# RWKV-style mixing layer followed by expert-choice mixture of sixteen experts

A Trainium2 kernel in raw Bass, and a series of changes to it. Each change is traced through the code, then its result is given.

The kernel normalises 4096 tokens, runs a time-mix and a channel-mix block over eight sequences, then routes `CAP` tokens to each of sixteen experts. Each engine has its own instruction stream, and hand-overs between engines go through named semaphores, raised on the producer's side and awaited by the consumer. In the expert loop the pool gathers token rows through `idx_g`, the tensor engine runs `fc1_pair` and `fc2_pair` with operands split into high and low parts, the scalar engine applies `Gelu`, and the vector engine forms the gated rows `yg[k]` in `result`. The pool's `scatter` then adds those rows into `out` by indirect DMA, with `idx_s` holding the row numbers. Buffers `xe`, `yg`, `idx_g`, `idx_s` and the PSUM pair `(R_, O_)` alternate between two slots, indexed by `k`.

## The inputs

The reference program's inputs, by name, type and shape:

~~~text
L0_attn_x: float32 [8, 512, 256]
L0_attn_ln1_g: float32 [256]
L0_attn_ln1_b: float32 [256]
L0_attn_ln2_g: float32 [256]
L0_attn_ln2_b: float32 [256]
L0_attn_att_time_mix: float32 [1, 1, 256]
L0_attn_att_combined_mix: float32 [1, 1, 256]
L0_attn_time_decay: float32 [256]
L0_attn_time_first: float32 [256]
L0_attn_Wk: float32 [256, 256]
L0_attn_Wv: float32 [256, 256]
L0_attn_Wr: float32 [256, 256]
L0_attn_Wo: float32 [256, 256]
L0_attn_ffn_time_mix: float32 [1, 1, 256]
L0_attn_ffn_combined_mix: float32 [1, 1, 256]
L0_attn_Fk: float32 [1024, 256]
L0_attn_Fv: float32 [256, 1024]
L0_attn_Fr: float32 [256, 256]
L0_ffn_norm_weight: float32 [256]
L0_ffn_router_weight: float32 [16, 256]
L0_ffn_router_bias: float32 [16]
L0_ffn_fc1_weight: float32 [16, 1024, 256]
L0_ffn_fc1_bias: float32 [16, 1024]
L0_ffn_fc2_weight: float32 [16, 256, 1024]
L0_ffn_fc2_bias: float32 [16, 256]
~~~

## The kernel

This version passes the check below. Parts that the changes do not touch are left out, as marked.

~~~python
import numpy as np
import concourse.bass as bass
from concourse import mybir
from contextlib import ExitStack
F32, F32R, BF16, I32 = mybir.dt.float32, mybir.dt.float32r, mybir.dt.bfloat16, mybir.dt.int32
U32 = mybir.dt.uint32
ALU, ACT, AX = mybir.AluOpType, mybir.ActivationFunctionType, mybir.AxisListType
P = 128
NSEQ, T, C = 8, 512, 256
N = NSEQ * T
CC = C // P
TT = T // P
NT = N // P
H = 4 * C
HF = H // P
E, F, CAP = 16, 1024, N // 16
FF = F // P
HALVES = CAP // P
SEG = P // E
ROW = C + E
EPS = 1e-5
K_CLAMP = 60.0
MAG_BITS = 31
STEPS = 5
DVE_PASS = 39
(LN1_G, LN1_B, LN2_G, LN2_B, TM1, CM1, TM2, CM2, DECAY, FIRST, NORM_W) = range(11)
IDENT, BLOCK, TRI = 0, P, 2 * P
IOTA16 = 3 * P
PCOL = IOTA16 + 16
TILE = PCOL + 1
DIAG = TILE + NT
NCONST = DIAG + 8
def build(nc, x, params, w_proj, w_fk, w_fv, router_w, router_b, fc1, fc1_b, fc2, fc2_b, const, bits_i, bits_f, out):
    rows = nc.dram_tensor("token_rows", (N, ROW), F32).ap()
    logit_rows = nc.dram_tensor("logit_rows", (NSEQ, E, T), F32).ap()
    index_rows = nc.dram_tensor("index_rows", (E, CAP), F32).ap()
    ctx = ExitStack()
    with ctx:
        def sb(name, shape, dt=F32):
            return ctx.enter_context(nc.sbuf_tensor(name, shape, dt))
        def sem(name):
            return ctx.enter_context(nc.semaphore(name))
# ... lines 43 to 60 left out
        cnt = sb("cnt", [P, 2])
        idx = sb("idx", [P, 2 * E], U32)
        stat = sb("stat", [P, 10, NT])
        st = sb("st", [P, NT, 6])
# ... lines 65 to 69 left out
        ROUNDED = 22528
        rounded = sb("rounded", [P, ROUNDED], F32R)
        taken = [0]
        def round_take(n):
            taken[0] += n
            assert taken[0] <= ROUNDED, taken[0]
            return rounded[:, taken[0] - n:taken[0]]
# ... lines 77 to 88 left out
        ARENA = 17200
        arena = sb("arena", [P, ARENA])
        at = [0]
        def take(n):
            at[0] += n
            assert at[0] <= ARENA, at[0]
            return arena[:, at[0] - n:at[0]]
        x1p = [take(CC * (T + 2)).rearrange("p (c t) -> p c t", c=CC) for _ in range(2)]
        def chunks():
            return take(CC * T).rearrange("p (c t) -> p c t", c=CC)
# ... lines 99 to 114 left out
        ones = take(T)
        lt, ex, pt, pm, mt = (take(NT * E) for _ in range(5))
        ph_i, pl_i = (take(NT * E).bitcast(I32) for _ in range(2))
        ph, pl = (take(NT * E // 2).bitcast(BF16) for _ in range(2))
# ... lines 119 to 139 left out
        idx_g = sb("idx_g", [P, 2, HALVES], U32)
        idx_s = sb("idx_s", [P, 2, HALVES], U32)
        ps = [ctx.enter_context(nc.psum_tensor(f"pair{i}", [P, 2, T], F32)) for i in range(4)]
        K_, V_, R_, O_ = ps
        const_in, proj_in, fk_in, fv_in, router_in, b1_in = (sem(n) for n in (
            "const_in", "proj_in", "fk_in", "fv_in", "router_in", "b1_in"))
        x_in = [sem(f"x_in{g}") for g in range(4)]
        dve_done, act_done = sem("dve_done"), sem("act_done")
        zero_done, var_ready, rstd_ready, var2_ready, rstd2_ready = (sem(n) for n in (
            "zero_done", "var_ready", "rstd_ready", "var2_ready", "rstd2_ready"))
        arena_b, mixing_ready = sem("arena_b"), sem("mixing_ready")
        z_ready, zT_psum, zT_ready = sem("z_ready"), sem("zT_psum"), sem("zT_ready")
        lg_psum, lg_ready = sem("lg_psum"), sem("lg_ready")
        z_stored = [sem("z_stored0"), sem("z_stored1")]
        lg_stored = [sem("lg_stored0"), sem("lg_stored1")]
        xsel_in = sem("xsel_in")
        x1_ready, u1_ready, xm1_ready, u1_used = sem("x1_ready"), sem("u1_ready"), sem("xm1_ready"), sem("u1_used")
        k_done, r_done, v_done = sem("k_done"), sem("r_done"), sem("v_done")
        ek_ready, th_ready, v_used, th_used = sem("ek_ready"), sem("th_ready"), sem("v_used"), sem("th_used")
        y_ready, wo_done, x2_ready, x2tok = sem("y_ready"), sem("wo_done"), sem("x2_ready"), sem("x2tok")
        v2_ready, r2_ready, ln2_ready = sem("v2_ready"), sem("r2_ready"), sem("ln2_ready")
        z2_ready, z2T_done, u2_ready, xm2_ready = sem("z2_ready"), sem("z2T_done"), sem("u2_ready"), sem("xm2_ready")
        fr_done, thf_ready, fk_done, relu_done, hh_ready = (sem(n) for n in (
            "fr_done", "thf_ready", "fk_done", "relu_done", "hh_ready"))
        hl_ready, h_used = sem("hl_ready"), sem("h_used")
        clamp_ready = sem("clamp_ready")
        x3_ready, rwn_ready = sem("x3_ready"), sem("rwn_ready")
        x4_ready, x4tok, out_ready = sem("x4_ready"), sem("x4tok"), sem("out_ready")
        xres_in, out_stored = sem("xres_in"), sem("out_stored")
        cnt_ready, total_done = sem("cnt_ready"), sem("total_done")
        tok_psum, exp_ready, gates_ready, gates_stored = (sem(n) for n in (
            "tok_psum", "exp_ready", "gates_ready", "gates_stored"))
        sub_ready = sem("sub_ready")
        tail_cnt, tail_psum, onehots_ready, ids_psum = (sem(n) for n in (
            "tail_cnt", "tail_psum", "onehots_ready", "ids_psum"))
        ids_ready, ids_stored, idr_in, idT_psum, idx_ready = (sem(n) for n in (
            "ids_ready", "ids_stored", "idr_in", "idT_psum", "idx_ready"))
        w1_in, w2_in, b2_in = ([sem(f"{n}_in{i}") for i in range(2)] for n in ("w1", "w2", "b2"))
        idx_g_early, idx_g_ready, idx_s_ready = sem("idx_g_early"), sem("idx_g_ready"), sem("idx_s_ready")
        rows_in = [sem("rows_in0"), sem("rows_in1")]
        w1h_ready, w1l_ready, w2h_ready, w2l_ready = (sem(n) for n in ("w1h_ready", "w1l_ready", "w2h_ready", "w2l_ready"))
        xeT_psum, xeT_ready, xeh_ready, xel_ready = (sem(n) for n in ("xeT_psum", "xeT_ready", "xeh_ready", "xel_ready"))
        fc1_done, gelu_done, heh_ready, hel_ready, fc2_done, ye_ready, yg_ready = (sem(n) for n in (
            "fc1_done", "gelu_done", "heh_ready", "hel_ready", "fc2_done", "ye_ready", "yg_ready"))
        added = sem("added")
        def product3(o, wh, wl, xh, xl, start, stop):
            nc.tensor.matmul(o, wh, xh, start=start, stop=False)
            nc.tensor.matmul(o, wh, xl, start=False, stop=False)
            return nc.tensor.matmul(o, wl, xh, start=False, stop=stop)
        class Chain:
            def __init__(self, eng, s, per_round=()):
                self.eng, self.s, self.base, self.n = eng, s, 0, 0
                self.per_round = list(per_round)
            def step(self, ins):
                self.n += 1
                return ins.then_inc(self.s, 1)
            def join(self, behind=0):
                self.eng.wait_ge(self.s, self.base + (self.n - behind))
            def link(self, ins):
                self.step(ins)
                self.join()
                return ins
            def begin(self):
                self.start, self.base, self.n = self.base + self.n, 0, 0
                self.per, self.i = self.per_round.pop(0), 0
            def round(self, i):
                assert self.i == 0 or self.n == self.per, (self.n, self.per)
                self.base, self.n, self.i = self.start + i * self.per, 0, 1
            def end(self, rounds):
                assert self.n == self.per, (self.n, self.per)
                self.base, self.n = self.start + rounds * self.per, 0
        def after(eng, signal, value):
            if not (isinstance(value, int) and value <= 0):
                eng.wait_ge(signal, value)
        def tell(eng, ins, signal, value):
            ins.then_inc(signal, 1)
            eng.wait_ge(signal, value)
        def passes(eng, chain, body):
            chain.begin()
            with eng.Fori(0, (NSEQ - 2) // 2) as j:
                for k in range(2):
                    chain.round(2 * j + k)
                    body(1 + 2 * j + k, (1 + k) % 2)
            chain.round(NSEQ - 2)
            body(NSEQ - 1, (NSEQ - 1) % 2)
        def pairs(eng, chain, n, body):
# ... lines 226 to 233 left out
            chain.end(n)
        def first_of(i):
            return isinstance(i, int) and i == 0
        def last_of(i, n):
            return isinstance(i, int) and i == n - 1
        def experts(eng, body):
            body(0, 0)
            with eng.Fori(0, (E - 2) // 2) as j:
                for k in range(2):
                    body(1 + 2 * j + k, (1 + k) % 2)
            body(E - 1, (E - 1) % 2)
        block = ctx.enter_context(nc.Block())
        @block.sync
        def _(sp):
# ... lines 248 to 274 left out
            with sp.Fori(0, NSEQ - 1) as b:
                sp.wait_ge(out_ready, b + 1)
                sp.dma_start(out_b[bass.ds(b, 1), :, :, :].rearrange("b p j c -> (b p) j c"), obuf).then_inc(out_stored, 16)
                sp.wait_ge(out_stored, 16 * (b + 1))
                sp.dma_start(xres, x_b[bass.ds(b + 1, 1), :, :, :].rearrange("b p j c -> (b p) j c")).then_inc(xres_in, 16)
            sp.wait_ge(out_ready, NSEQ)
            sp.dma_start(out_b[NSEQ - 1], obuf).then_inc(out_stored, 16)
            sp.wait_ge(u1_ready, NSEQ)
            sp.dma_start(w1[0], fc1[0]).then_inc(w1_in[0], 16)
            sp.dma_start(w2[0], fc2[0]).then_inc(w2_in[0], 16)
            sp.wait_ge(out_stored, 16 * NSEQ)
            sp.wait_ge(gates_ready, 1)
            gate_rows = rows.rearrange("(s q p) r -> p q s r", s=SEG, p=P)
# ... lines 288 to 302 left out
            with sp.Fori(1, E // 2) as j:
                for k in range(2):
# ... lines 305 to 308 left out
                    sp.dma_start(w2[k], fc2[bass.ds(e, 1), :, :, :].rearrange("e p f d -> (e p) f d")).then_inc(w2_in[k], 16)
                    sp.wait_ge(ye_ready, e - 1)
                    sp.dma_start(b2[k], fc2_b[bass.ds(e, 1), :].to_broadcast([P, C])).then_inc(b2_in[k], 16)
        @block.gpsimd
        def _(pool):
            G = nc.gpsimd
            pool.wait_ge(zero_done, 1)
            pool.wait_ge(var_ready, 1)
            G.tensor_tensor(stat[:, 4, :], stat[:, 3, :], negh[:, :], ALU.pow).then_inc(rstd_ready, 1)
            pool.wait_ge(var2_ready, 1)
            G.tensor_tensor(stat[:, 6, :], stat[:, 5, :], negh[:, :], ALU.pow).then_inc(rstd2_ready, 1)
            def rstd2(b):
                pool.wait_ge(v2_ready, b + 1)
                G.tensor_tensor(sm[:, 5, :], sm[:, 4, :], negh[:, 0:TT], ALU.pow).then_inc(r2_ready, 1)
            def hidden_low(b):
                for f in range(HF):
                    pool.wait_ge(hh_ready, b * HF + f + 1)
                    G.tensor_tensor(h_l[f % 3], h32[f % 2][:, :], h_h[f % 3].bitcast(F32), ALU.subtract).then_inc(hl_ready, 1)
            rstd2(0)
            with pool.Fori(1, NSEQ) as b:
                hidden_low(b - 1)
                rstd2(b)
            hidden_low(NSEQ - 1)
            pool.wait_ge(gates_stored, 16 * TT)
            pool.wait_ge(idx_ready, 1)
            pool.wait_ge(out_stored, 16 * NSEQ)
            def gather(e, k):
                early = isinstance(e, int) and e < 2
                after(pool, xel_ready, 0 if early else e - 1)
                G.tensor_copy(idx_g[:, k, :], idx[:, bass.ds(2 * e, 2)]).then_inc(idx_g_early if early else idx_g_ready, 1)
                pool.wait_ge(idx_ready, 1)
                pool.wait_ge(*((idx_g_early, e + 1) if early else (idx_g_ready, e - 1)))
                for h in range(HALVES):
                    G.indirect_dma_start(out=xe[k][:, h, :], out_offset=None, in_=rows,
                                         in_offset=bass.IndirectOffsetOnAxis(ap=idx_g[:, k, h:h + 1], axis=0)).then_inc(rows_in[k], 16)
            def scatter(e, k):
                pool.wait_ge(yg_ready, e + 1)
                after(pool, added, 2 * 16 * e)
                G.tensor_copy(idx_s[:, k, :], idx[:, bass.ds(2 * e, 2)]).then_inc(idx_s_ready, 1)
                pool.wait_ge(idx_ready, 1)
                pool.wait_ge(idx_s_ready, e + 2)
                for h in range(HALVES):
                    G.indirect_dma_start(out=out, out_offset=bass.IndirectOffsetOnAxis(ap=idx_s[:, k, h:h + 1], axis=0),
                                         in_=yg[k][:, h, :], in_offset=None, compute_op=ALU.add).then_inc(added, 16)
            def w1_low(e, k):
                pool.wait_ge(w1h_ready, e + 1)
                G.tensor_tensor(w1_l[k], w1[k], w1_h[k].bitcast(F32), ALU.subtract).then_inc(w1l_ready, 1)
            def slot(e, k):
                if not last_of(e, E):
                    gather(e + 1, 1 - k)
                    w1_low(e + 1, 1 - k)
                if not first_of(e):
                    scatter(e - 1, 1 - k)
            G.tensor_copy(idx_s[:, 0, :], idx[:, 0:2]).then_inc(idx_s_ready, 1)
            gather(0, 0)
            w1_low(0, 0)
            experts(pool, slot)
            scatter(E - 1, 1)
            pool.wait_ge(added, 2 * 16 * E)
        @block.scalar
        def _(act):
            ch = Chain(act, act_done, [0, 2])
            A = nc.scalar
            act.wait_ge(const_in, 32)
            ch.link(A.activation(decay[:, :], prm[:, DECAY, :], ACT.Exp))
            ch.link(A.activation(decay[:, :], decay[:, :], ACT.Exp, scale=-1.0))
            A.activation(first[:, :], prm[:, FIRST, :], ACT.Exp).then_inc(mixing_ready, 1)
            act.wait_ge(router_in, 64)
            def stage_a(b, k, early):
                pair = (K_, V_)[k]
                act.wait_ge(zT_psum, b + 1)
                A.activation(zT_c[:, :, bass.ds(b * T, T)], pair[:, :, :], ACT.Copy).then_inc(zT_ready, 1)
                act.wait_ge(lg_psum, b + 1)
                if not early:
                    act.wait_ge(lg_stored[k], 8 * (b - k))
                A.activation(lgs[k], R_[0:E, k, :], ACT.Identity, bias=rb[:, 0:1]).then_inc(lg_ready, 1)
            pairs(act, ch, NSEQ, stage_a)
            def mix_in(b, k):
                for c in range(CC):
                    ch.step(A.activation(x1p[k][:, c, 1:T + 1], zT_c[:, c, bass.ds(b * T, T)], ACT.Identity,
                                         scale=prm[:, LN1_G, c:c + 1], bias=prm[:, LN1_B, c:c + 1]))
                ch.join()
                for c in range(CC):
                    last = A.activation(u[:, c, :], x1p[k][:, c, 1:T + 1], ACT.Copy, scale=prm[:, TM1, c:c + 1])
                last.then_inc(u1_ready, 1)
            def attention(b):
                act.wait_ge(clamp_ready, b + 1)
                A.activation(ek, ek, ACT.Exp).then_inc(ek_ready, 1)
                act.wait_ge(r_done, b + 1)
                after(act, y_ready, b)
                A.activation(th, R_[:, :, :], ACT.Tanh, scale=0.5).then_inc(th_ready, 1)
            def ffn(b):
                act.wait_ge(fr_done, b + 1)
                A.activation(thf, R_[:, :, :], ACT.Tanh, scale=0.5).then_inc(thf_ready, 1)
                for f in range(HF + 1):
                    if f < HF:
                        if f >= 2:
                            act.wait_ge(hh_ready, b * HF + f - 1)
                        act.wait_ge(fk_done, b * HF + f + 1)
                        A.activation(hr[f % 2][:, :], K_[:, f % 2, :], ACT.Relu).then_inc(relu_done, 1)
                    if f > 0:
                        act.wait_ge(relu_done, b * HF + f)
                        g = f - 1
                        if g >= 2:
                            act.wait_ge(hl_ready, b * HF + g - 1)
                        if g >= 3:
                            act.wait_ge(h_used, b * HF + g - 2)
                        A.activation(h32[g % 2][:, :], hr[g % 2][:, :], ACT.Square)
                        A.activation(h_h[g % 3], hr[g % 2][:, :], ACT.Square).then_inc(hh_ready, 1)
            def norm2(b):
                act.wait_ge(ln2_ready, b + 1)
                after(act, z2T_done, b)
                for j in range(TT):
                    last = A.activation(z2[:, j, :], K_[:, j // 2, (j % 2) * C:(j % 2 + 1) * C], ACT.Identity,
                                        scale=sm[:, 5, j:j + 1], bias=sm[:, 6, j:j + 1])
                last.then_inc(z2_ready, 1)
                act.wait_ge(z2T_done, b + 1)
                after(act, x4_ready, b)
                for c in range(CC):
                    last = A.activation(x3p[:, c, 1:T + 1], V_[:, c, :], ACT.Identity,
                                        scale=prm[:, LN2_G, c:c + 1], bias=prm[:, LN2_B, c:c + 1])
                last.then_inc(x3_ready, 1)
                act.wait_ge(x3_ready, b + 1)
                after(act, xm2_ready, b)
                for c in range(CC):
                    last = A.activation(u[:, c, :], x3p[:, c, 1:T + 1], ACT.Copy, scale=prm[:, TM2, c:c + 1])
                last.then_inc(u2_ready, 1)
            act.wait_ge(arena_b, 1)
            mix_in(0, 0)
            attention(0)
            mix_in(1, 1)
            norm2(0)
            def one(b, k):
                attention(b)
                last_one = isinstance(b, int)
                if not last_one:
                    act.wait_ge(x2_ready, b)
                    act.wait_ge(xm1_ready, b + 1)
                    mix_in(b + 1, 1 - k)
                ffn(b - 1)
                norm2(b)
            passes(act, ch, one)
            ffn(NSEQ - 1)
            act.wait_ge(sub_ready, 1)
            A.activation(ex, lt, ACT.Exp).then_inc(exp_ready, 1)
            def w_high(e, k, w, w_h, w_in, used, ready):
                act.wait_ge(w_in[k], 8 * (e - k) + 16)
                after(act, used, 4 * (e - 1))
                A.activation(w_h[k], w[k], ACT.Copy).then_inc(ready, 1)
            def w1_high(e, k):
                w_high(e, k, w1, w1_h, w1_in, fc1_done, w1h_ready)
            def w2_high(e, k):
                w_high(e, k, w2, w2_h, w2_in, fc2_done, w2h_ready)
            def rows_to_channels(e, k):
                act.wait_ge(xeT_psum, e + 1)
                after(act, xel_ready, e - 1)
                for c in range(CC):
                    last = A.activation(xeT[k][:, c, :], K_[:, k, c * CAP:(c + 1) * CAP], ACT.Copy,
                                        scale=prm[:, NORM_W, c:c + 1])
                last.then_inc(xeT_ready, 1)
            def gelu(e, fp):
                act.wait_ge(fc1_done, 4 * e + fp + 1)
                if not (first_of(e) and fp < 2):
                    act.wait_ge(hel_ready, 4 * e + fp - 1)
                for i in range(2):
                    last = A.activation(he[fp % 2][:, i, :], V_[:, fp % 2, i * CAP:(i + 1) * CAP], ACT.Gelu,
                                        bias=b1f[:, bass.ds(e * FF + 2 * fp + i, 1)])
                last.then_inc(gelu_done, 1)
            def slot(e, k):
                more = not last_of(e, E)
                gelu(e, 0)
                if more:
                    w1_high(e + 1, 1 - k)
                gelu(e, 1)
                if more:
                    rows_to_channels(e + 1, 1 - k)
                gelu(e, 2)
                if more:
                    w2_high(e + 1, 1 - k)
                gelu(e, 3)
# ... lines 489 to 495 left out
        def _(pe):
            ch = Chain(pe, act_done, [0, 0, 0])
            M = nc.tensor
            pe.wait_ge(const_in, 32)
            def stage_a(b, k, early):
# ... lines 501 to 508 left out
                pe.wait_ge(zT_ready, b + 1)
                if early and k == 0:
                    pe.wait_ge(rwn_ready, 1)
                if not early:
# ... lines 513 to 517 left out
            def total():
                return M.matmul(V_[:, 0, 0:1], cst[:, BLOCK:BLOCK + P], cnt[:, 0:1], start=True, stop=True)
            pe.wait_ge(cnt_ready, 1)
            total().then_inc(total_done, 1)
            def project(w, out_pair, sig):
                for m in range(CC):
                    for c in range(CC):
                        o = slice(m * P, (m + 1) * P)
                        last = product3(out_pair[:, m, :], wproj_h[:, w, c, o], wproj_l[:, w, c, o],
                                        *(v[:, c, :] for v in ((y_h, y_l) if w == 3 else (xm2_h, xm2_l) if w == 4 else (xm1_h, xm1_l))),
                                        start=(c == 0), stop=(c == CC - 1))
                last.then_inc(sig, 1)
            def kvr(b):
                pe.wait_ge(xm1_ready, b + 1)
                after(pe, z2_ready, b)
                project(0, K_, k_done)
                project(2, R_, r_done)
                after(pe, u2_ready, b)
                project(1, V_, v_done)
            def hidden_out(b, f):
                pe.wait_ge(hl_ready, b * HF + f + 1)
                for m in range(CC):
                    o = slice(m * P, (m + 1) * P)
                    last = product3(O_[:, m, :], wfv_h[:, f, o], wfv_l[:, f, o], h_h[f % 3], h_l[f % 3],
                                    start=(f == 0), stop=(f == HF - 1))
                last.then_inc(h_used, 1)
            def ffn(b, search):
                pe.wait_ge(xm2_ready, b + 1)
                if search:
                    pe.wait_ge(th_ready, b + 2)
                project(4, R_, fr_done)
                for f in range(HF):
                    if f >= 2:
                        pe.wait_ge(relu_done, b * HF + f - 1)
                    elif search and f == 0:
                        pe.wait_ge(ek_ready, b + 2)
                    for c in range(CC):
                        o = slice(f * P, (f + 1) * P)
                        last = product3(K_[:, f % 2, :], wfk_h[:, c, o], wfk_l[:, c, o], xm2_h[:, c, :], xm2_l[:, c, :],
                                        start=(c == 0), stop=(c == CC - 1))
                    last.then_inc(fk_done, 1)
                    if search and f % 2 == 0:
                        step_total(b, f // 2)
                    if f >= 2:
                        hidden_out(b, f - 2)
                if search:
                    step_total(b, 4)
                hidden_out(b, HF - 2)
                hidden_out(b, HF - 1)
            def step_total(b, i):
                if i < STEPS:
                    pe.wait_ge(cnt_ready, b * STEPS + i + 2)
                    total().then_inc(total_done, 1)
            def attention_out(b):
                pe.wait_ge(y_ready, b + 1)
                project(3, V_, wo_done)
            def to_tokens(pair, src, sig):
                for j in range(TT):
                    for c in range(CC):
                        last = M.transpose(pair[:, j // 2, (j % 2) * C + c * P:(j % 2) * C + (c + 1) * P],
                                           src[:, c, j * P:(j + 1) * P], ident)
                last.then_inc(sig, 1)
            def x4_tokens(b):
                pe.wait_ge(x4_ready, b + 1)
                pe.wait_ge(thf_ready, b + 1)
                to_tokens(R_, x4T, x4tok)
            def norm2(b):
                pe.wait_ge(x2_ready, b + 1)
                after(pe, relu_done, HF * b)
                to_tokens(K_, x2T, x2tok)
                pe.wait_ge(z2_ready, b + 1)
                for c in range(CC):
                    for j in range(TT):
                        last = M.transpose(V_[:, c, j * P:(j + 1) * P], z2[:, j, c * P:(c + 1) * P], ident)
                last.then_inc(z2T_done, 1)
# ... lines 593 to 596 left out
            def one(b, k):
                kvr(b)
                ffn(b - 1, True)
                attention_out(b)
                x4_tokens(b - 1)
                norm2(b)
# ... lines 603 to 614 left out
            for q in range(TT):
                last = M.transpose(V_[:, 1, q * P:(q + 1) * P], pos[:, q * P:(q + 1) * P], ident)
            last.then_inc(tail_psum, 1)
            pe.wait_ge(onehots_ready, 1)
            for n in range(NT):
                for g in range(2):
                    lo, hi = (n * E + g * 8) * 16, (n * E + g * 8 + 8) * 16
                    last = M.matmul(O_[:, g, 0:256], onehot[:, lo:hi], place[:, 2 * lo:2 * hi], start=(n == 0), stop=(n == NT - 1))
            last.then_inc(ids_psum, 1)
            pe.wait_ge(idr_in, 16)
            M.transpose(K_[:, 1, 0:2 * E], idr, cst[0:2 * E, IDENT:IDENT + 2 * E]).then_inc(idT_psum, 1)
            def rows_to_channels(e, k):
                pe.wait_ge(rows_in[k], 16 * (e - k) + 32)
                after(pe, xeT_ready, e - 1)
                for c in range(CC):
                    for h in range(HALVES):
                        last = M.transpose(K_[:, k, c * CAP + h * P:c * CAP + (h + 1) * P], xe[k][:, h, c * P:(c + 1) * P], ident)
                last.then_inc(xeT_psum, 1)
            def fc1_pair(e, k, fp):
                if fp == 0:
                    pe.wait_ge(w1l_ready, e + 1)
                    pe.wait_ge(xel_ready, e + 1)
                if not (first_of(e) and fp < 2):
                    pe.wait_ge(gelu_done, 4 * e + fp - 1)
                for i in range(2):
                    f = slice((2 * fp + i) * P, (2 * fp + i + 1) * P)
                    for c in range(CC):
                        last = product3(V_[:, fp % 2, i * CAP:(i + 1) * CAP], w1_h[k][:, c, f], w1_l[k][:, c, f],
                                        xe_h[k][:, c, :], xe_l[k][:, c, :], start=(c == 0), stop=(c == CC - 1))
                last.then_inc(fc1_done, 1)
            def fc2_pair(e, k, fp):
                if fp == 0:
                    pe.wait_ge(w2l_ready, e + 1)
                pe.wait_ge(hel_ready, 4 * e + fp + 1)
                for i in range(2):
                    for h in range(HALVES):
                        t = slice(h * P, (h + 1) * P)
                        last = product3((R_, O_)[k][:, h, 0:C], he_h[fp][:, i, t], he_l[fp][:, i, t],
                                        w2_h[k][:, 2 * fp + i, :], w2_l[k][:, 2 * fp + i, :],
                                        start=(fp == 0 and i == 0), stop=(fp == 3 and i == 1))
                last.then_inc(fc2_done, 1)
            def slot(e, k):
                fc1_pair(e, k, 0)
                if not first_of(e):
                    fc2_pair(e - 1, 1 - k, 2)
                fc1_pair(e, k, 1)
                if not first_of(e):
                    fc2_pair(e - 1, 1 - k, 3)
                if not last_of(e, E):
                    rows_to_channels(e + 1, 1 - k)
                fc1_pair(e, k, 2)
                fc2_pair(e, k, 0)
                fc1_pair(e, k, 3)
                fc2_pair(e, k, 1)
            pe.wait_ge(idx_ready, 1)
            rows_to_channels(0, 0)
            experts(pe, slot)
            fc2_pair(E - 1, 1, 2)
            fc2_pair(E - 1, 1, 3)
        @block.vector
        def _(dve):
            ch = Chain(dve, dve_done, [0, DVE_PASS])
            V = nc.vector
            V.memset(negh[:, :], -0.5).then_inc(zero_done, 1)
            for g in range(4):
                dve.wait_ge(x_in[g], 16)
                for t in range(8 * g, 8 * g + 8):
                    ins = V.bn_stats(st[:, t, :], xall[:, t * C:(t + 1) * C])
            ch.link(ins)
            def moments(s, mean, dif, m2, var, tmp):
                ch.step(V.tensor_tensor(mean, s[:, :, 1], s[:, :, 4], ALU.add))
                ch.step(V.tensor_tensor(dif, s[:, :, 1], s[:, :, 4], ALU.subtract))
                ch.link(V.tensor_tensor(m2, s[:, :, 2], s[:, :, 5], ALU.add))
                ch.step(V.tensor_scalar(mean, mean, 0.5, None, ALU.mult))
                ch.link(V.scalar_tensor_tensor(tmp, dif, 0.25, dif, ALU.mult, ALU.mult))
                ch.link(V.scalar_tensor_tensor(var, m2, 1.0 / C, tmp, ALU.mult, ALU.add))
# ... lines 691 to 707 left out
            def stage_a(b, k, early):
                if not early:
                    dve.wait_ge(z_stored[k], 8 * (b - k))
                    dve.wait_ge(zT_psum, b - 1)
                for j in range(TT):
                    t = b * TT + j
                    ins = V.tensor_scalar(zst[k][:, j, :], xall[:, bass.ds(t * C, C)], stat[:, 8, bass.ds(t, 1)],
                                          stat[:, 9, bass.ds(t, 1)], ALU.mult, ALU.add)
                ins.then_inc(z_ready, 1)
# ... lines 717 to 745 left out
            def count():
                V.tensor_scalar(junk[:, :], xs[:, :], cand[:, 0:1].bitcast(F32), None, ALU.is_ge, ALU.add,
                                accum_out=cnt[:, 0:1]).then_inc(cnt_ready, 1)
            def decide(b, i):
                s = (b - 1) * STEPS + i
                dve.wait_ge(total_done, s + 2)
                ch.link(V.tensor_scalar(rej[:, :], V_[:, 0, 0:1], sgn[:, 2:3], bit_f[:, bass.ds(s, 1)], ALU.is_lt, ALU.mult))
                ch.link(V.scalar_tensor_tensor(cand[:, 0:1], rej[:, :], bit_i[:, bass.ds(s + 1, 1)], cand[:, 0:1],
                                               ALU.bitwise_xor, ALU.bitwise_xor))
            def mix(b, src, u, shift, cm, hi, lo, ready):
                ch.step(V.scalar_tensor_tensor(xm[:, 0, :], src[:, 0, 0:T], shift[:, 0:1], u[:, 0, :], ALU.mult, ALU.add))
                ch.link(V.scalar_tensor_tensor(xm[:, 1, :], src[:, 1, 0:T], shift[:, 1:2], u[:, 1, :], ALU.mult, ALU.add))
                ch.link(V.scalar_tensor_tensor(xm[:, 1, :], src[:, 1, 2:T + 2], prm[:, cm, 1:2], xm[:, 1, :], ALU.mult, ALU.add))
                ch.link(V.tensor_copy(hi[:, :, :], xm))
                tell(dve, V.tensor_tensor(lo[:, :, :], xm, hi[:, :, :].bitcast(F32), ALU.subtract), ready, b + 1)
            def wkv(b, search):
# ... lines 762 to 790 left out
                if search:
                    decide(b, 3)
                    count()
                after(dve, wo_done, b)
                ch.link(V.tensor_copy(y_h[:, :, :], kv))
                if search:
                    decide(b, 4)
                tell(dve, V.tensor_tensor(y_l[:, :, :], kv, y_h[:, :, :].bitcast(F32), ALU.subtract), y_ready, b + 1)
            def mix1(b, k):
                dve.wait_ge(u1_ready, b + 1)
                mix(b, x1p[k], u, shift1, CM1, xm1_h, xm1_l, xm1_ready)
            def ffn_end(b):
                dve.wait_ge(h_used, HF * (b + 1))
                dve.wait_ge(thf_ready, b + 1)
                ch.link(V.scalar_tensor_tensor(x4T, thf, 1.0, O_[:, :, :], ALU.add, ALU.mult))
                tell(dve, V.tensor_tensor(x4T, x4T, x3p[:, :, 1:T + 1], ALU.add), x4_ready, b + 1)
            def ffn_out(b):
                dve.wait_ge(x4tok, b + 1)
                dve.wait_ge(xres_in, 16 * b + 16)
                tell(dve, V.tensor_tensor(obuf.rearrange("p (a j) c -> p a (j c)", a=2), R_[:, :, :],
                                        xres.rearrange("p (a j) c -> p a (j c)", a=2), ALU.add), out_ready, b + 1)
            def residual1(b, k):
                dve.wait_ge(wo_done, b + 1)
                tell(dve, V.tensor_tensor(x2T, V_[:, :, :], x1p[k][:, :, 1:T + 1], ALU.add), x2_ready, b + 1)
            def norm2(b):
                dve.wait_ge(x2tok, b + 1)
                after(dve, z2_ready, b)
                for j in range(TT):
                    ins = V.bn_stats(st2[:, j, :], K_[:, j // 2, (j % 2) * C:(j % 2 + 1) * C])
                ch.link(ins)
                moments(st2, sm[:, 0, :], sm[:, 1, :], sm[:, 2, :], sm[:, 3, :], sm[:, 7, :])
                V.tensor_scalar(sm[:, 4, :], sm[:, 3, :], EPS, None, ALU.add).then_inc(v2_ready, 1)
                dve.wait_ge(r2_ready, b + 1)
                tell(dve, V.scalar_tensor_tensor(sm[:, 6, :], sm[:, 0, :], -1.0, sm[:, 5, :], ALU.mult, ALU.mult), ln2_ready, b + 1)
            def mix2(b):
                dve.wait_ge(u2_ready, b + 1)
                mix(b, x3p, u, shift2, CM2, xm2_h, xm2_l, xm2_ready)
# ... lines 828 to 834 left out
            def one(b, k):
                wkv(b, True)
                if not isinstance(b, int):
                    mix1(b + 1, 1 - k)
                ffn_end(b - 1)
                residual1(b, k)
                ffn_out(b - 1)
                norm2(b)
                mix2(b)
# ... lines 844 to 846 left out
            def per_token(v):
                return v.rearrange("p (n e) -> p n e", e=E)
            def over_experts(v):
                return v.unsqueeze(2).to_broadcast([P, NT, E])
            dve.wait_ge(out_stored, 16 * NSEQ)
            dve.wait_ge(tok_psum, 1)
            ch.step(V.memset(ones, 1.0))
            logits = K_[:, 0, :].rearrange("p (n e) -> p n e", e=E)
            ch.link(V.tensor_reduce(smx[:, 0, :], logits, AX.X, ALU.max))
            tell(dve, V.tensor_tensor(per_token(lt), logits, over_experts(smx[:, 0, :]), ALU.subtract), sub_ready, 1)
            ch.link(V.tensor_scalar(sgn[:, 3:4], cand[:, 0:1].bitcast(F32), sgn[:, 1:2], None, ALU.mult))
            ch.step(V.tensor_scalar(gt, xsel[:, :], sgn[:, 3:4], None, ALU.is_gt, ALU.add, accum_out=cnt[:, 0:1]))
            tell(dve, V.tensor_scalar(eq, xsel[:, :], sgn[:, 3:4], None, ALU.is_equal, ALU.add, accum_out=cnt[:, 1:2]), tail_cnt, 1)
            dve.wait_ge(exp_ready, 1)
            ch.link(V.tensor_reduce(smx[:, 1, :], per_token(ex), AX.X, ALU.add))
            ch.link(V.reciprocal(smx[:, 1, :], smx[:, 1, :]))
            ch.link(V.tensor_tensor(per_token(pt), per_token(ex), over_experts(smx[:, 1, :]), ALU.mult))
            dve.wait_ge(tail_psum, 1)
            ch.step(V.tensor_scalar(sgn[:, 4:5], V_[:, 0, 0:1], -1.0, float(CAP), ALU.mult, ALU.add))
# ... lines 866 to 889 left out
            def sixteen(v):
                return v.unsqueeze(2).to_broadcast([P, NT * E, 16])
            iota_all = iota_b.unsqueeze(1).to_broadcast([P, NT * E, 16])
            place_v = place.rearrange("p (n k l) -> p n k l", k=2, l=16)
            ch.step(V.tensor_tensor(onehot.rearrange("p (n l) -> p n l", l=16), sixteen(ph), iota_all, ALU.is_equal))
            ch.link(V.tensor_tensor(place_v[:, :, 0, :], sixteen(pl), iota_all, ALU.is_equal))
            p5 = place.rearrange("p (n e k l) -> p n e k l", e=E, k=2, l=16)
            tiles = tile_b.unsqueeze(2).unsqueeze(3).to_broadcast([P, NT, E, 16])
            ch.link(V.tensor_tensor(p5[:, :, :, 1, :], p5[:, :, :, 0, :], tiles, ALU.mult))
            tell(dve, V.tensor_scalar(place_v[:, :, 0, :], place_v[:, :, 0, :], cst[:, PCOL:PCOL + 1], None, ALU.mult), onehots_ready, 1)
            dve.wait_ge(ids_psum, 1)
            for g in range(2):
                ch.link(V.tensor_tensor(diag, O_[:, g, 0:256].rearrange("p (e k) -> p e k", e=8),
                                        cst[:, DIAG:DIAG + 8].unsqueeze(2).to_broadcast([P, 8, 32]), ALU.mult))
                ch.link(V.tensor_reduce(ids[:, g, :], diag.rearrange("p e k -> p k e"), AX.X, ALU.add))
            tell(dve, V.scalar_tensor_tensor(idf, ids[:, :, 16:32], float(P), ids[:, :, 0:16], ALU.mult, ALU.add), ids_ready, 1)
            dve.wait_ge(idT_psum, 1)
            V.tensor_copy(idx[:, :], K_[:, 1, 0:2 * E]).then_inc(idx_ready, 1)
            def split_rows(e, k):
                dve.wait_ge(xeT_ready, e + 1)
                V.tensor_copy(gate[:, k, :], xe[k][:, :, bass.ds(e + C, 1)].rearrange("p h o -> p (h o)"))
                after(dve, fc1_done, 4 * (e - 1))
                tell(dve, V.tensor_copy(xe_h[k], xeT[k]), xeh_ready, e + 1)
                V.tensor_tensor(xe_l[k], xeT[k], xe_h[k].bitcast(F32), ALU.subtract).then_inc(xel_ready, 1)
            def split_hidden(e, fp):
                dve.wait_ge(gelu_done, 4 * e + fp + 1)
                if not first_of(e):
                    dve.wait_ge(fc2_done, 4 * e + fp - 3)
                tell(dve, V.tensor_copy(he_h[fp], he[fp % 2]), heh_ready, 4 * e + fp + 1)
                V.tensor_tensor(he_l[fp], he[fp % 2], he_h[fp].bitcast(F32), ALU.subtract).then_inc(hel_ready, 1)
            def w2_low(e, k):
                dve.wait_ge(w2h_ready, e + 1)
                V.tensor_tensor(w2_l[k], w2[k], w2_h[k].bitcast(F32), ALU.subtract).then_inc(w2l_ready, 1)
            def result(e, k):
                dve.wait_ge(fc2_done, 4 * e + 4)
                dve.wait_ge(b2_in[k], 8 * (e - k) + 16)
                dve.wait_ge(idx_s_ready, e + 1)
                tell(dve, V.tensor_tensor(ye, (R_, O_)[k][:, :, 0:C], b2[k].unsqueeze(1).to_broadcast([P, HALVES, C]), ALU.add),
                     ye_ready, e + 1)
                for h in range(HALVES):
                    ins = V.tensor_scalar(yg[k][:, h, :], ye[:, h, :], gate[:, k, h:h + 1], None, ALU.mult)
                tell(dve, ins, yg_ready, e + 1)
            def slot(e, k):
                more = not last_of(e, E)
                split_hidden(e, 0)
                split_hidden(e, 1)
                if not first_of(e):
                    result(e - 1, 1 - k)
                if more:
                    split_rows(e + 1, 1 - k)
                split_hidden(e, 2)
                if more:
                    w2_low(e + 1, 1 - k)
                split_hidden(e, 3)
            split_rows(0, 0)
            w2_low(0, 0)
            experts(dve, slot)
            result(E - 1, 1)
def kernel(**inputs):
    import concourse.bacc as bacc
    from concourse.bass_utils import run_bass_kernel_spmd
    A = {k: np.asarray(v) for k, v in inputs.items()}
    a = {k[len("L0_attn_"):]: v for k, v in A.items() if k.startswith("L0_attn_")}
    m = {k[len("L0_ffn_"):]: v for k, v in A.items() if k.startswith("L0_ffn_")}
    def chans(v):
        return v.reshape(CC, P).T
    def stationary(w):
        return w.T.reshape(w.shape[1] // P, P, w.shape[0]).transpose(1, 0, 2)
    params = np.stack([chans(v) for v in (
        a["ln1_g"], a["ln1_b"], a["ln2_g"], a["ln2_b"], a["att_time_mix"], a["att_combined_mix"], a["ffn_time_mix"],
# ... lines 960 to 990 left out
    for name, v in arrays.items():
        given[f"in_{name}"] = np.ascontiguousarray(v)
        aps.append(nc.dram_tensor(f"in_{name}", v.shape, mybir.dt.from_np(v.dtype), kind="ExternalInput").ap())
    aps.append(nc.dram_tensor("y", (N, C), F32, kind="ExternalOutput").ap())
# ... lines 995 to 998 left out
~~~

## The check

Each version is built for the chip and then run in the instruction-level simulator with its race detector on. The run must end, and the outputs must be finite and agree with the reference within bounds. A version can fail by a data race (a PSUM bank conflict among them), a semaphore race, a deadlock, NaN or inf, wrong values, a read of memory that it has not written, or a refusal by the build. The simulator fills memory that was never written with NaN and refuses most reads of bytes that still belong to an earlier tile.

## Change 1, to the kernel above

~~~diff
--- before.py
+++ after.py
@@ -175,7 +175,8 @@
         ids_ready, ids_stored, idr_in, idT_psum, idx_ready = (sem(n) for n in (
             "ids_ready", "ids_stored", "idr_in", "idT_psum", "idx_ready"))
         w1_in, w2_in, b2_in = ([sem(f"{n}_in{i}") for i in range(2)] for n in ("w1", "w2", "b2"))
-        idx_g_early, idx_g_ready, idx_s_ready = sem("idx_g_early"), sem("idx_g_ready"), sem("idx_s_ready")
+        idx_g_early, idx_g_ready, idx_s_early, idx_s_ready = (sem(n) for n in (
+            "idx_g_early", "idx_g_ready", "idx_s_early", "idx_s_ready"))
         rows_in = [sem("rows_in0"), sem("rows_in1")]
         w1h_ready, w1l_ready, w2h_ready, w2l_ready = (sem(n) for n in ("w1h_ready", "w1l_ready", "w2h_ready", "w2l_ready"))
         xeT_psum, xeT_ready, xeh_ready, xel_ready = (sem(n) for n in ("xeT_psum", "xeT_ready", "xeh_ready", "xel_ready"))
@@ -359,7 +360,6 @@
                     w1_low(e + 1, 1 - k)
                 if not first_of(e):
                     scatter(e - 1, 1 - k)
-            G.tensor_copy(idx_s[:, 0, :], idx[:, 0:2]).then_inc(idx_s_ready, 1)
             gather(0, 0)
             w1_low(0, 0)
             experts(pool, slot)
@@ -645,6 +645,7 @@
             def fc2_pair(e, k, fp):
                 if fp == 0:
                     pe.wait_ge(w2l_ready, e + 1)
+                    after(pe, ye_ready, e - 1)
                 pe.wait_ge(hel_ready, 4 * e + fp + 1)
                 for i in range(2):
                     for h in range(HALVES):
~~~

The change declares a semaphore `idx_s_early`, removes the pool's copy into `idx_s[:, 0, :]` before `gather(0, 0)` together with its increment of `idx_s_ready`, and adds a `ye_ready` wait to `fc2_pair`. Two things are to be checked: whether the `idx_s_ready` waits in `scatter` and `result` are reached by the remaining increments, and whether the `ye_ready` wait can be met before `fc2_pair` proceeds.

Without the early copy, the pool block raises `idx_s_ready` only at `G.tensor_copy(idx_s[:, k, :], idx[:, bass.ds(2 * e, 2)])` in `scatter`, so the first increment belongs to `scatter(0)`. Ahead of that copy stands `pool.wait_ge(yg_ready, e + 1)`, threshold 1. The first `yg_ready` increment is the last `tell` of `result(0)`, and `result(0)` must first pass `dve.wait_ge(idx_s_ready, e + 1)`, also threshold 1.

In slot 1 the vector engine therefore holds at `idx_s_ready` 0 for the pool, while the pool holds at `yg_ready` 0 for the vector engine. The circle is closed. A second fault, `pool.wait_ge(idx_s_ready, e + 2)` with only e + 1 copies issued, lies behind the `yg_ready` wait, so the pool never gets to it.

`after(pe, ye_ready, e - 1)` emits nothing at e = 0 and asks for 0 at e = 1. At e = 2 it asks for `result(0)`, which precedes `w2_low(2)` in the vector engine's slot 1, so the `w2l_ready` wait above it already implies it. It has no part in the circle.

Verdict: it deadlocks.

Result: the version deadlocked.

~~~text
DeadlockException: Deadlock detected!
simulate(): machine quiescent with 8 timeline(s) still parked — deadlock:
  Core 0: DVE waits for PL, PL waits for DVE.
  The program has branches, so an instruction said to be still to come may never run.
  Core 0: DVE is stuck at I-3810 (TensorTensor, kernel.py:928): idx_s_ready (Sem191) is 0 and must be >= 1. PL I-327 (TensorCopy, kernel.py:348) would add 1, but comes 2 instructions after I-325, where PL is stuck; 3 more instructions would add to it.
  Core 0: PL is stuck at I-325 (RegisterAlu, just before kernel.py:348): yg_ready (Sem208) is 0 and must be >= 1. DVE I-3813 (TensorScalarPtr, kernel.py:931) would add 1, but comes 2 instructions after I-3810, where DVE is stuck; 3 more instructions would add to it.
[cut]
~~~

## Change 2, to the kernel above

~~~diff
--- before.py
+++ after.py
@@ -359,7 +359,6 @@
                     w1_low(e + 1, 1 - k)
                 if not first_of(e):
                     scatter(e - 1, 1 - k)
-            G.tensor_copy(idx_s[:, 0, :], idx[:, 0:2]).then_inc(idx_s_ready, 1)
             gather(0, 0)
             w1_low(0, 0)
             experts(pool, slot)
~~~

The change removes the pool's copy of `idx[:, 0:2]` into `idx_s[:, 0, :]` before `gather(0, 0)`, along with its increment of `idx_s_ready`. Two things are to be checked: whether `scatter` fills `idx_s[:, k, :]` before its indirect DMAs read it, and whether the remaining increments of `idx_s_ready` reach the values that `scatter` and `result` wait for.

In `scatter(e, k)` the copy into `idx_s[:, k, :]` stands before both indirect DMAs, and `pool.wait_ge(idx_s_ready, e + 2)` stands between them. For e = 0 the slot is 0, and the copy writes the same `idx[:, 0:2]` that the removed line wrote. No DMA can be issued on an unfilled slot.

The pool block's remaining increments are one per scatter, so `scatter(0)` makes the first. Its copy lies behind `pool.wait_ge(yg_ready, e + 1)`, threshold 1. The first `yg_ready` increment is the final `tell` of `result(0)`. Before any of its work, `result(0)` stops at `dve.wait_ge(idx_s_ready, e + 1)`, threshold 1, with the count at 0.

So in slot 1 the vector engine needs the pool's copy, the pool needs `yg_ready` from the vector engine, and both counts stay 0: a deadlock. The e + 2 in `scatter` is a second fault, since copies 0 to e give only e + 1. The pool stops at `yg_ready` before that line, so the circle is met first.

Verdict: it deadlocks.

Result: the version deadlocked.

~~~text
DeadlockException: Deadlock detected!
simulate(): machine quiescent with 8 timeline(s) still parked — deadlock:
  Core 0: DVE waits for PL, PL waits for DVE.
  The program has branches, so an instruction said to be still to come may never run.
  Core 0: DVE is stuck at I-3807 (TensorTensor, kernel.py:926): idx_s_ready (Sem190) is 0 and must be >= 1. PL I-327 (TensorCopy, kernel.py:347) would add 1, but comes 2 instructions after I-325, where PL is stuck; 3 more instructions would add to it.
  Core 0: PL is stuck at I-325 (RegisterAlu, just before kernel.py:347): yg_ready (Sem207) is 0 and must be >= 1. DVE I-3810 (TensorScalarPtr, kernel.py:929) would add 1, but comes 2 instructions after I-3807, where DVE is stuck; 3 more instructions would add to it.
[cut]
~~~

## Change 3, to the kernel above

~~~diff
--- before.py
+++ after.py
@@ -343,6 +343,8 @@
                                          in_offset=bass.IndirectOffsetOnAxis(ap=idx_g[:, k, h:h + 1], axis=0)).then_inc(rows_in[k], 16)
             def scatter(e, k):
                 pool.wait_ge(yg_ready, e + 1)
+                if first_of(e):
+                    pool.wait_ge(out_stored, 16 * NSEQ)
                 after(pool, added, 2 * 16 * e)
                 G.tensor_copy(idx_s[:, k, :], idx[:, bass.ds(2 * e, 2)]).then_inc(idx_s_ready, 1)
                 pool.wait_ge(idx_ready, 1)
@@ -415,6 +417,9 @@
                             act.wait_ge(h_used, b * HF + g - 2)
                         A.activation(h32[g % 2][:, :], hr[g % 2][:, :], ACT.Square)
                         A.activation(h_h[g % 3], hr[g % 2][:, :], ACT.Square).then_inc(hh_ready, 1)
+                    if last_of(b, NSEQ) and f == 1:
+                        act.wait_ge(sub_ready, 1)
+                        A.activation(ex, lt, ACT.Exp).then_inc(exp_ready, 1)
             def norm2(b):
                 act.wait_ge(ln2_ready, b + 1)
                 after(act, z2T_done, b)
@@ -449,8 +454,6 @@
                 norm2(b)
             passes(act, ch, one)
             ffn(NSEQ - 1)
-            act.wait_ge(sub_ready, 1)
-            A.activation(ex, lt, ACT.Exp).then_inc(exp_ready, 1)
             def w_high(e, k, w, w_h, w_in, used, ready):
                 act.wait_ge(w_in[k], 8 * (e - k) + 16)
                 after(act, used, 4 * (e - 1))
~~~

The change moves the `sub_ready` wait and the `Exp` from `lt` to `ex` into the last sequence's `ffn` at `f == 1`, and adds an `out_stored` wait to `scatter` under `first_of(e)`. Two things are to be checked: whether `sub_ready` can be signalled before the rest of that `ffn` is issued, and whether every scatter into `out` follows the stores from `obuf`.

NSEQ and HF are both 8. In the scalar engine's `ffn(7)`, f = 0 issues a Relu, and f = 1 issues the second Relu and the Squares of g = 0, bringing `hh_ready` to 57. Next comes `act.wait_ge(sub_ready, 1)`. The vector engine raises `sub_ready` only after `dve.wait_ge(out_stored, 16 * NSEQ)`, 128. The sync loop's seven stores give 112; the eighth is behind `sp.wait_ge(out_ready, NSEQ)`.

The eighth `out_ready` is `ffn_out(7)`, behind `x4tok` 8, behind `x4_ready` 8 from `ffn_end(7)`, which waits for `h_used` 64. `hidden_out(7, 1)` needs `hl_ready` 58, and `hidden_low(7)` needs `hh_ready` 58 for that. The Square raising it belongs to f = 2, behind the `sub_ready` wait. `h_used` stops at 57 and the circle closes: deadlock.

For the scatters, `pool.wait_ge(out_stored, 16 * NSEQ)` already precedes all gathers and scatters in the pool's stream. The added line emits nothing: `scatter(e - 1, 1 - k)` first runs inside `Fori`, where e - 1 is no Python integer, so `first_of` is false. It neither protects nor blocks anything.

Verdict: it deadlocks.

Result: the version deadlocked.

~~~text
DeadlockException: Deadlock detected!
simulate(): machine quiescent with 48 timeline(s) still parked — deadlock:
  core 0 I-133: parked on SemWait { wait: SyncWait { sync_type: semaphore, id: 163, ant_name: Some("out_ready"), wait_mode: sem_ge_imm, wait_value: Some(8), wait_reg: None }, receive_overhead_ns: 0 }
  core 0 I-2058: parked on DeviceAcquire { device: Engine { engine: PE, component: WAIT_STAGE }, role: OTHER, parts: DeviceParts { mask: 65535, mode: 0 } }
  core 0 I-2058: parked on SemWait { wait: SyncWait { sync_type: semaphore, id: 156, ant_name: Some("hl_ready"), wait_mode: sem_ge_imm, wait_value: Some(58), wait_reg: None }, receive_overhead_ns: 29 }
  core 0 I-2059: parked on DeviceAcquire { device: Engine { engine: PE, component: WAIT_STAGE }, role: OTHER, parts: DeviceParts { mask: 65535, mode: 0 } }
[cut]
~~~
